# A change to a kernel

A Trainium2 kernel in raw Bass. Each change is traced through the code before it is run; then its result is given, and at the end why.

## The inputs

From the reference program:

~~~python
kernel_name = 'mk_vit_tower_d2_tok_img1024_r4_3e6fa6'
~~~

The reference program's inputs, by name, type and shape:

~~~text
x: float32 [16, 3, 112, 112]
L0_tok_W: float32 [256, 768]
L0_attn_Wq: float32 [256, 256]
L0_attn_Wk: float32 [256, 256]
L0_attn_Wv: float32 [256, 256]
L0_attn_Wb: float32 [256, 4]
L0_attn_conv_q: float32 [4, 256]
L0_attn_conv_k: float32 [4, 256]
L0_attn_conv_v: float32 [4, 256]
L0_attn_g_rms: float32 [64]
L0_attn_Wo: float32 [256, 256]
L0_attn_ln_g: float32 [256]
L0_attn_ln_b: float32 [256]
L0_ffn_wr: float32 [256, 8]
L0_ffn_br: float32 [8]
L0_ffn_w1: float32 [8, 256, 1024]
L0_ffn_b1: float32 [8, 1024]
L0_ffn_w2: float32 [8, 1024, 256]
L0_ffn_b2: float32 [8, 256]
L1_attn_norm_in_w: float32 [256]
L1_attn_conv_w: float32 [256, 1, 4]
L1_attn_conv_b: float32 [256]
L1_attn_q_w: float32 [256, 1024]
L1_attn_k_w: float32 [256, 1024]
L1_attn_v_w: float32 [256, 1024]
L1_attn_out_w: float32 [1024, 256]
L1_attn_alpha_w: float32 [256, 1024]
L1_attn_alpha_b: float32 [1024]
L1_attn_beta_w: float32 [256, 16]
L1_attn_beta_b: float32 [16]
L1_attn_head_norm_w: float32 [16, 64]
L1_attn_u1_w: float32 [256, 64]
L1_attn_u1_b: float32 [64]
L1_attn_u2_w: float32 [64, 256]
L1_attn_u2_b: float32 [256]
L1_attn_ff_norm_w: float32 [256]
L1_attn_ff_w1: float32 [256, 1024]
L1_attn_ff_w3: float32 [256, 1024]
L1_attn_ff_w2: float32 [1024, 256]
L1_ffn_w1: float32 [1024, 256]
L1_ffn_b1: float32 [1024]
L1_ffn_w2: float32 [256, 1024]
L1_ffn_b2: float32 [256]
~~~

## The kernel

This version passes the check below. Parts that the changes do not touch are left out, as marked.

~~~python
import concourse.bass as bass
from concourse import mybir
from contextlib import ExitStack
F32 = mybir.dt.float32
BF16 = mybir.dt.bfloat16
I32 = mybir.dt.int32
E4M3 = mybir.dt.float8e4
E5M10 = mybir.dt.float16
ALU = mybir.AluOpType
ACT = mybir.ActivationFunctionType
AX = mybir.AxisListType
P = 128
B, T, TP = 16, 49, 64
D, KT = 256, 2
BP, HB = B // 2, B // 2
HN = HB * T
PATCH, PK = 768, 6
E, FF, FT = 8, 1024, 8
H0, H1, DH = 4, 16, 64
TAPS = 4
LEVELS = (1, 2, 4, 8, 16, 32)
LAG = 3
NT = 14
BL = 25
NSLOT = 24
# ... lines 26 to 28 left out
for _name, _n in (("convq", 8), ("convk", 8), ("convv", 8), ("g_rms", 1), ("ln_g", 2), ("ln_b", 2),
                  ("norm_in", 2), ("conv_w", 8), ("conv_b", 2), ("alpha_b", 8), ("head_norm", 8),
                  ("u1_b", 1), ("u2_b", 2), ("ff_norm", 2), ("ffn_b1", 8), ("ffn_b2", 2)):
    PAR[_name] = (_at, _n)
# ... lines 33 to 39 stand in the diff
NCON = _at
MASK, _at = {}, 0
for _name, _n in [("strict", T), ("upto", T), ("diag", T)] + [(f"level{h}", NSLOT) for h in LEVELS[:3]]:
    MASK[_name] = (_at, _n)
    _at += _n
NMASK = _at
def tower(nc, patches, tok_w, qkv0_w, wo0, small_w, moe_w1, moe_w2, moe_b1, moe_b2, rows, params, consts, masks,
          qka_w, v_w, out_w, u2_w, ff_w13, ff_w2, ffn_w1, ffn_w2, out):
    ctx = ExitStack()
    with ctx:
        def sb(name, cols, dt=F32):
            return ctx.enter_context(nc.sbuf_tensor(name, [P, cols], dt))
        def sem(name):
            return ctx.enter_context(nc.semaphore(name))
# ... lines 54 to 59 left out
        H = sb("H", KT * B * TP)[:, :].rearrange("p (k b t) -> p k b t", k=KT, b=B)
        X = sb("X", KT * B * TP)[:, :].rearrange("p (k b t) -> p k b t", k=KT, b=B)
        Y = sb("Y", KT * B * TP)[:, :].rearrange("p (k b t) -> p k b t", k=KT, b=B)
        work = sb("work", 4 * B * TP)
        WK = work[:, :].rearrange("p (s b t) -> p s b t", s=4, b=B)
        XC, SQ = WK[:, 0:2], WK[:, 2:4]
        sd = sb("sd", 2 * HN)[:, :].rearrange("p (n b t) -> p n b t", n=2, b=HB)
# ... lines 67 to 70 left out
        beta_tok = sb("beta_tok", P)
# ... lines 72 to 83 left out
        PS = ctx.enter_context(nc.psum_tensor("PS", [P, 8, 512], F32))
        def bank(i, p=slice(0, P)):
            return PS[p, i, 0:HN].rearrange("p (b t) -> p b t", b=HB)
        def c(name):
            return con[:, CON[name][0]:CON[name][0] + CON[name][1]]
        def mask(name):
            return msk[:, MASK[name][0]:MASK[name][0] + MASK[name][1]]
        def pcol(name, j=0, p=slice(0, P)):
            return par[p, PAR[name][0] + j:PAR[name][0] + j + 1]
        def half(x, n, t0=0):
            if len(x.shape) == 3:
                return x[:, HB * n:HB * n + HB, t0:t0 + T]
            return x[:, :, HB * n:HB * n + HB, t0:t0 + T]
        def over(x, k):
            return x.unsqueeze(1).broadcast_to([x.shape[0], k] + list(x.shape[1:]))
        wb0 = small[:, 0:8].rearrange("p (k n) -> p k n", k=2)
        wr = small[:, 8:24].rearrange("p (k n) -> p k n", k=2)
        wb1 = small[:, 24:56].rearrange("p (k n) -> p k n", k=2)
        u1 = small[:, 56:184].rearrange("p (k n) -> p k n", k=2)
        br_rows, bb_rows = row[:, 0:8], row[:, 8:24]
# ... lines 104 to 139 left out
        XP1 = at(S0, KT * B * 52).rearrange("p (k b t) -> p k b t", k=KT, b=B)
        big = B * TP
        NSET, BT = 4, B * T
        K_SET = [at(S0 + 4 * BT * i, BT).rearrange("p (b t) -> p b t", b=B) for i in range(NSET)]
        KQ_SET = [at(S0 + 4 * BT * i + BT, 2 * BT).rearrange("p (c b t) -> p c b t", c=2, b=B) for i in range(NSET)]
        FIRST_SET = [at(S0 + 4 * BT * i, 3 * BT).rearrange("p (x n) -> p x n", x=3)[:, 0:3:2] for i in range(NSET)]
        DECAY_SET = [at(S0 + 4 * BT * i + 3 * BT, BT).rearrange("p (b t) -> p b t", b=B) for i in range(NSET)]
        VW = work[:, 2 * big:4 * big].rearrange("p (k n) -> p k n", k=KT)
        OW = at(S0 + 8200 + 6272, FT * D).rearrange("p (f n) -> p f n", f=FT)
        GW = [at(S0 + 12800 + i * KT * 3 * P, KT * 3 * P).rearrange("p (k c n) -> p k c n", k=KT, c=3) for i in range(2)]
        FW13 = at(S0, KT * 2 * 1024).rearrange("p (k c n) -> p k c n", k=KT, c=2)
        FW2 = at(S0 + 4096, FT * D).rearrange("p (f n) -> p f n", f=FT)
# ... lines 152 to 154 left out
        G1 = at(12544, 3 * B * T).rearrange("p (s n) -> p s n", s=3)
        HQ = at(15544, 4 * B * T // 4).bitcast(E4M3).rearrange("p (s n) -> p s n", s=4)
        YQ = at(18680, 2 * B * T // 2).bitcast(E5M10).rearrange("p (k b t) -> p k b t", k=KT, b=B)
        BQ = at(20248, 1).bitcast(E5M10)
# ... lines 159 to 165 stand in the diff
        zeroed = sem("zeroed")
        fill_ready = sem("fill_ready")
# ... lines 168 to 188 stand in the diff
                        m.then_inc(self.s["mean_summed"], 1)
                spin(10, 7)
                for n in range(2):
                    pe.wait_ge(self.s["squared"], self.v + n + 1)
                    for k in range(KT):
                        for q in range(4):
                            b = HB * n + 2 * q
                            m = nc.tensor.matmul(
                                PS[32 * q:32 * q + 32, 2 + n, 0:2 * T].rearrange("p (b t) -> p b t", b=2),
# ... lines 198 to 222 stand in the diff
            def dve_center(self, dve):
                if self.center:
                    for n in range(2):
                        dve.wait_ge(self.s["mean_summed"], self.vc + n + 1)
                        nc.vector.tensor_tensor(half(XC, n), half(self.src, n), over(bank(n), KT),
                                                ALU.subtract).then_inc(self.s["centred"], 1)
            def dve_invert(self, dve):
                for n in range(2):
                    dve.wait_ge(self.s["rooted"], self.v + n + 1)
# ... lines 232 to 238 stand in the diff
                for n in range(2):
                    nc.vector.tensor_tensor(half(self.dst, n), half(XC, n), over(self.spread(dve, n), KT),
                                            ALU.mult).then_inc(self.s["done"], 1)
        def conv(dve, dst, src, name, c0, bias, s, base):
            nc.vector.tensor_scalar(dst, src[:, :, 3:52], pcol(name, c0 + 3), bias, ALU.mult,
                                    *(() if bias is None else (ALU.add,))).then_inc(s, 1)
            for i, j in enumerate((2, 1, 0)):
                dve.wait_ge(s, base + i + 1)
                nc.vector.scalar_tensor_tensor(dst, src[:, :, j:j + T], pcol(name, c0 + j), dst,
                                               ALU.mult, ALU.add).then_inc(s, 1)
        class Delta:
            s = {n: sem("delta_" + n) for n in (
# ... lines 251 to 254 left out
            def __init__(self, before, nh, A, PT, W, U, DL, OT, NS, TS, root_bias, root_add, eps, gain, OW):
                self.nh, self.S = nh, nh * BP
                self.A, self.PT, self.W, self.U, self.D, self.OT, self.OW = A, PT, W, U, DL, OT, OW
                self.root_bias, self.root_add, self.eps, self.gain = root_bias, root_add, eps, gain
                if TS is not None:
                    self.TSf = TS[0:self.S]
                    self.NS = NS[0:self.S].rearrange("p (t c i) -> p t c i", t=BL, c=2)
                    self.NS4 = NS[0:self.S].rearrange("p (t s j) -> p t s j", t=BL, s=4)
                    self.TS4 = self.TSf.rearrange("p (t x) -> p t x", x=ROW)[:, :, 0:4 * SYS] \
                        .rearrange("p t (s j) -> p t s j", s=4)
                self.Am = A.rearrange("p h b t -> p (h b) t")
                self.Um = U.rearrange("p h b t -> p (h b) t")
                self.before = before.totals() if before else {}
                self.EARLY = 2 if nh > 4 else 0
            def totals(self):
                nh = self.nh
                return dict(sums_turned=1, rooted=2, lengths=self.n_lengths + 2, cols_turned=1, turned_in=self.NGI, a_masked=1,
                            rows_in=self.NGI, unit=2, step=2 * (BL - 1),
# ... lines 273 to 279 stand in the diff
            NGO = len(GROUPS)
            ZT = [work[:, 1024 + 512 * i:1536 + 512 * i].rearrange("p (b v) -> p b v", b=BP) for i in range(2)]
# ... lines 282 to 299 left out
                nc.tensor.transpose(PS[0:self.S, bank_, 0:P], beta_kk[:, 0:self.S], c("ident"))
                nc.tensor.transpose(PS[0:self.S, bank_, P:2 * P], beta_k[:, 0:self.S], c("ident")) \
# ... lines 302 to 411 left out
            def pe_apply(self, pe, between=None):
# ... lines 413 to 424 left out
                for i in range(self.nh + 5):
# ... lines 426 to 460 left out
                    if 0 <= h:
                        self.kept(pe, "delta", h)
                        self.kept(pe, "out", h - 2)
                        for b in range(BP):
                            for cc in range(2):
                                r = self.part(cc)
                                m = nc.tensor.matmul(PS[r, 6 + h % 2, b * DH:(b + 1) * DH],
                                                     self.PT[r, h, b, :], self.D[r, h, b, :], start=True, stop=True)
                        m.then_inc(self.s["out_mm"], 1)
                    if 0 <= i - self.nh - 1 < self.EARLY:
# ... lines 471 to 480 stand in the diff
                self.kept(pe, "out", self.nh - 1)
# ... lines 482 to 492 left out
            def keep_out(self, eng, op, h):
                self.wait(eng, "out_mm", h + 1)
# ... lines 495 to 580 left out
            def __init__(self, *args):
                Delta.__init__(self, *args)
                self.NSw = NS0.rearrange("p (t j) -> p t j", t=BL)
                self.TSf = TS0
                self.TSw = TS0.rearrange("p (t x) -> p t x", t=BL)
# ... lines 586 to 662 left out
        tok_mm, tok_kept = sem("tok_mm"), sem("tok_kept")
        ln_a = Norm(H, X, "eps5")
# ... lines 665 to 668 left out
        v0_turned, v0_kept = sem("v0_turned"), sem("v0_kept")
        pairs0_mm, pairs0_kept = sem("pairs0_mm"), sem("pairs0_kept")
        delta0 = WideDelta(None, H0, A0, PT0, W0, U0, D0, OT0, None, None, c("eps6"), None, 1e-5,
                       lambda j: pcol("g_rms"), WO0)
        wo_kept = sem("wo_kept")
        ln_b = Norm(Y, Y, "eps5")
        aff, res0 = sem("ln_affine"), sem("residual0")
        ln_c = Norm(H, X, "eps5")
        sc_mm, sc_step, ranks_mm, x_turned, x_kept, cleared, scattered = [sem("route_" + x) for x in (
            "scores", "step", "ranks", "turned", "x_kept", "cleared", "scattered")]
        gathered = [sem(f"answers_gathered{i}") for i in range(BP // 2)]
        stored = [sem(f"answers_stored{i}") for i in range(2)]
        xs_loaded = [sem(f"rows_loaded{i}") for i in range(NT)]
# ... lines 682 to 689 stand in the diff
        lv_mm, lv_kept, lv_act, lv_moving, lv_keys, lv_ends = [
            sem("level_" + x) for x in ("mm", "kept", "kept_act", "moving", "keys", "ends")]
        delta1 = Delta(delta0, H1, A1, PT1, W1, U1, D1, OT1, NS1, TS1, 0.0, 1e-6, 1e-6,
                       lambda j: pcol("head_norm", j), OW)
        gate_mm, gate_act = sem("gate_mm"), sem("gate_act")
        ow_kept = sem("ow_kept")
        rms_ff = Norm(X, None, "eps6", center=False)
        rff = sem("rms_ff_out")
        ff_mm, ff_silu, ff_g, ff_down, ff_res = [sem("ff_" + x) for x in ("mm", "silu", "gated", "down", "res")]
# ... lines 699 to 706 stand in the diff
            if h == 32:
                return x[:, :, 17:T].unsqueeze(2)
# ... lines 709 to 719 left out
        TURNED = 7 * (FT // 2 - 1) + LAG + 2
# ... lines 721 to 803 left out
        def keep_answers(dve, j):
# ... lines 805 to 807 left out
            nc.vector.tensor_tensor(YS[:, j % 2], PS[:, 2 + j % 2, 0:D], MB2[j % NW], ALU.add).then_inc(y_kept, 1)
# ... lines 809 to 816 stand in the diff
                             (small[:, :], small_w), (u2[:, :], u2_w), (row[:, :], rows)):
                sp.dma_start(dst, src).then_inc(loads["consts"], 16)
            sp.dma_start(QW, qkv0_w).then_inc(loads["qkv0"], 16)
            sp.dma_start(WO0, wo0).then_inc(loads["wo0"], 16)
# ... lines 821 to 866 left out
        def _(pool):
# ... lines 868 to 891 left out
            def older_keys(g, k):
# ... lines 893 to 914 left out
                nc.gpsimd.tensor_tensor(e1, e1, e0, ALU.mult).then_inc(lv_ends, 1)
            pool.wait_ge(silu1, 2)
            for tau in range(N_STEPS):
# ... lines 918 to 922 left out
                if tau == TURNED:
                    pool.wait_ge(lv_mm, unit[FT - NSET + 1, 6] + 1)
                    delta1.pool_clear(pool)
# ... lines 926 to 934 stand in the diff
            for u in range(12):
                act.wait_ge(proj0, u + 1)
                nc.scalar.activation(CV[:, u // 2, HB * (u % 2):HB * (u % 2) + HB, 3:52], bank(4 + u % 4),
# ... lines 938 to 943 left out
            for j in range(6):
                act.wait_ge(conv0, 4 * (j + 1))
                x = dst0[j][:, :, 0:T]
                nc.scalar.activation(x, x, ACT.Silu).then_inc(silu0, 1)
# ... lines 948 to 960 left out
            for j in range(NT):
# ... lines 962 to 964 left out
                for f in range(FT):
                    if f % 4 == 0:
# ... lines 967 to 984 stand in the diff
                nc.scalar.activation(W1[:, b, n * 512:(n + 1) * 512], PS[:, value_bank(u), :], ACT.Copy).then_inc(v1_kept, 1)
            def keep_piece(g, u):
                cc, n = u // 2, u % 2
                dst = (KQ_SET[g % NSET][:, 1], K_SET[g % NSET], DECAY_SET[g % NSET])[cc]
                src = bank(piece[g, u] % 3)
# ... lines 990 to 995 left out
                if cc < 2:
                    nc.scalar.activation(half(dst, n), src, ACT.Copy).then_inc(g_copied, 1)
# ... lines 998 to 1000 left out
            def keep_level(g, k):
                pb = 4 + 2 * (g % 2)
                act.wait_ge(lv_mm, unit[g, k] + 1)
                src = PS[:, pb:pb + 2, :].rearrange("p h (m s) -> p h m s", s=32)
                dst = AP1[:, 2 * g:2 * g + 2].rearrange("p h b c t -> p h (b c) t")
# ... lines 1006 to 1019 left out
            for tau in range(N_STEPS):
                for x in range(2):
# ... lines 1022 to 1025 left out
                        if k >= 4:
                            keep_level(g, k)
# ... lines 1028 to 1034 stand in the diff
                act.wait_ge(gate_mm, 3 + u)
                nc.scalar.activation(half(Y[:, u // 2], u % 2), bank(4 + u), ACT.Sigmoid,
                                     bias=pcol("u2_b", u // 2)).then_inc(gate_act, 1)
# ... lines 1038 to 1041 left out
            for g in range(delta1.NGO):
# ... lines 1043 to 1047 left out
                if g == 4:
                    nc.scalar.activation(root[:, 0:1], c("ones")[:, 0:1], ACT.Sigmoid)
                delta1.act_out(act, g)
# ... lines 1051 to 1057 stand in the diff
                    if f >= 3:
# ... lines 1059 to 1064 stand in the diff
                if f >= 4:
                    act.wait_ge(l_down, f - 3)
                nc.scalar.activation(HQ[:, f % 4].rearrange("p (n x) -> p n x", n=2),
                                     PS[:, 4 + 2 * (f % 2):6 + 2 * (f % 2), 0:HN], ACT.Relu,
                                     bias=pcol("ffn_b1", f), saturate=False).then_inc(l_quant, 1)
            act.wait_ge(bq_step, 2)
            for v in range(4):
                k, n = v // 2, v % 2
                act.wait_ge(l_down, FT + v)
                nc.scalar.activation(YQ[:, k, HB * n:HB * n + HB], bank(v), ACT.Identity,
                                     bias=pcol("ffn_b2", k)).then_inc(l_kept, 1)
# ... lines 1076 to 1092 stand in the diff
                pe.wait_ge(Norm.s["done"], ln_a.vc + n + 1)
                if u >= 4:
# ... lines 1095 to 1140 left out
            for n in range(2):
                delta0.pe_rows(pe, n)
            delta0.pe_cols(pe, 5)
            delta0.wait(pe, "rows_in", 2)
# ... lines 1145 to 1152 stand in the diff
                    m = nc.tensor.matmul(PS[:, 4, b * E:(b + 1) * E],
                                         X[:, k, 2 * b:2 * b + 2].rearrange("p b t -> p (b t)"), wr[:, k],
# ... lines 1155 to 1174 left out
                    m = nc.tensor.transpose(PS[:, j % 2, k * P:(k + 1) * P], XS[:, j, k * P:(k + 1) * P], c("ident"))
# ... lines 1176 to 1206 left out
            for b in range(BP):
                if b % 2 == 0:
                    pe.wait_ge(gathered[b // 2], 32)
                if b >= 4:
                    pe.wait_ge(moe_res, b - 3)
# ... lines 1212 to 1232 stand in the diff
                if i >= 3:
                    pe.wait_ge(g_kept, i - 2)
# ... lines 1235 to 1245 left out
            def small(g, k):
# ... lines 1247 to 1261 left out
                for pair in range(BP):
                    for hd in range(2):
                        r = slice(DH * hd, DH * hd + DH)
                        for b in (2 * pair, 2 * pair + 1):
# ... lines 1266 to 1268 left out
                            else:
                                v = later(moving[r, :, b], LEVELS[k - 1])
                                o = o[:, pair * 64:pair * 64 + 64].rearrange("p (c s) -> p c s", c=2)
# ... lines 1272 to 1278 stand in the diff
                b, n = u // 2, u % 2
                if u >= V_TAIL + 4:
# ... lines 1281 to 1285 left out
            for tau in range(N_STEPS):
                for x in range(2):
# ... lines 1288 to 1291 left out
                        small(g, k)
                    for g, u in pieces(x, tau):
# ... lines 1294 to 1300 stand in the diff
                    delta1.wait(pe, "rooted", 2)
# ... lines 1302 to 1307 stand in the diff
            pe.wait_ge(v1_kept, V_TAIL)
            for g in range(delta1.NGI):
                if g == 3:
                    delta1.wait(pe, "lengths", delta1.n_lengths + 1)
# ... lines 1312 to 1314 left out
            def gate(u):
                nc.tensor.matmul(bank(4 + u), u2[0:DH, (u // 2) * P:(u // 2 + 1) * P], sd[0:DH, u % 2],
                                 start=True, stop=True).then_inc(gate_mm, 1)
            def ahead(g):
# ... lines 1319 to 1321 left out
                if g == 5:
                    pe.wait_ge(v1_kept, 2 * BP)
                    pe.wait_ge(gate_act, 2)
# ... lines 1325 to 1328 left out
            def gate_between(i):
                if i == 3:
                    pe.wait_ge(gate_act, 6)
            delta1.pe_out(pe, ahead)
# ... lines 1333 to 1339 stand in the diff
                for n in range(2):
                    if f:
                        pe.wait_ge(ff_g, 2 * (f - 1) + n + 1)
                    for cc in range(2):
                        for k in range(KT):
                            m = nc.tensor.matmul(bank(4 + 2 * n + cc), FW13[:, k, cc, f * P:(f + 1) * P],
                                                 half(SQ[:, k], n), start=(k == 0), stop=(k == KT - 1))
# ... lines 1347 to 1364 stand in the diff
            def l_up(f):
                if f >= 2:
# ... lines 1367 to 1386 left out
        def _(dve):
# ... lines 1388 to 1398 left out
            nc.vector.tensor_copy(ss[:, 0:HB, 0:T], bank(4)).then_inc(qk_done, 1)
# ... lines 1400 to 1402 left out
            for u in range(4):
                g, q_ = u // 2, u % 2
                dve.wait_ge(pairs0_mm, u + 1)
                src = PS[:, 2 * (u % 2):2 * (u % 2) + 2, 0:8 * T].rearrange("p h (b c t) -> p h b c t", b=4, c=2)
                for cc, (dst, name) in enumerate(((A0, "strict"), (PT0, "upto"))):
                    m = mask(name).unsqueeze(1).unsqueeze(1).broadcast_to([P, 2, 4, T])
                    nc.vector.copy_predicated(dst[:, 2 * g:2 * g + 2, 4 * q_:4 * q_ + 4, :], m, src[:, :, :, cc]) \
                        .then_inc(pairs0_kept, 1)
            delta0.dve_lengths(dve)
# ... lines 1412 to 1419 stand in the diff
            for n in range(2):
                for k in range(KT):
                    y = half(Y[:, k], n)
                    dve.wait_ge(Norm.s["done"], ln_b.vc + n + 1)
                    nc.vector.tensor_scalar(y, y, pcol("ln_g", k), pcol("ln_b", k), ALU.mult, ALU.add).then_inc(aff, 1)
                dve.wait_ge(aff, 2 * (n + 1))
                nc.vector.tensor_tensor(half(H, n), half(H, n), half(Y, n), ALU.add).then_inc(res0, 1)
# ... lines 1427 to 1443 left out
            for b in range(BP):
                dve.wait_ge(y_turned, b + 1)
                h = H[:, :, 2 * b:2 * b + 2, 0:T]
# ... lines 1447 to 1468 stand in the diff
                dve.wait_ge(lv_mm, unit[g, 0] + 1)
                src = PS[:, pb:pb + 2, 0:HN].rearrange("p h (b t) -> p h b t", b=BP)
                mk = mask("diag").unsqueeze(1).unsqueeze(1).broadcast_to([P, 2, BP, T])
                nc.vector.copy_predicated(PT1[:, 2 * g:2 * g + 2], mk, src).then_inc(lv_kept, 1)
            def keep_level(g, k):
                pb, h = 4 + 2 * (g % 2), LEVELS[k - 1]
                dve.wait_ge(lv_mm, unit[g, k] + 1)
                src = PS[:, pb:pb + 2, :].rearrange("p h (m s) -> p (h m) s", s=32)[:, :, 0:NSLOT]
                src = src.rearrange("p m (n i) -> p m n i", i=h)
                mk = over(mask(f"level{h}").rearrange("p (n i) -> p n i", i=h), 32)
                dst = blocks(AP1[:, 2 * g:2 * g + 2].rearrange("p h b c t -> p (h b c) t"), h)[:, :, :, 1]
                nc.vector.copy_predicated(dst, mk, src).then_inc(lv_kept, 1)
# ... lines 1481 to 1505 left out
            for tau in range(N_STEPS):
# ... lines 1507 to 1516 left out
                        later_moving(g, k + 1)
# ... lines 1518 to 1534 stand in the diff
            for n in range(2):
                scale = rms_ff.spread(dve, n)
                for k in range(KT):
                    nc.vector.scalar_tensor_tensor(half(SQ[:, k], n), half(X[:, k], n), pcol("ff_norm", k),
                                                   scale, ALU.mult, ALU.mult).then_inc(rff, 1)
            for f in range(FT):
                for n in range(2):
# ... lines 1542 to 1547 stand in the diff
                    b2c = par[:, PAR["ffn_b2"][0]:PAR["ffn_b2"][0] + 2]
                    nc.vector.tensor_copy(BQ, b2c).then_inc(bq_step, 1)
# ... lines 1550 to 1561 stand in the diff
                b = slice(HB * n, HB * n + HB)
                dve.wait_ge(l_kept, v + 1)
                nc.vector.tensor_tensor(RES[:, k, b], half(H[:, k], n), YQ[:, k, b], ALU.add).then_inc(fin, 1)
# ... lines 1565 to 1570 left out
def _constants(np):
    c = np.zeros((P, NCON), np.float32)
    def put(name, x, rows=P):
        c[:rows, CON[name][0]:CON[name][0] + CON[name][1]] = x
    r = np.arange(P)
    put("mean", 1.0 / D)
    put("pick", np.arange(62)[None] == 30 + r[:, None] // DH)
    put("ident", np.eye(P))
# ... lines 1579 to 1584 stand in the diff
    put("valid", valid)
    put("first", (r % TP < BL)[:, None])
    put("second", ((r % TP >= BL) & (r % TP < T))[:, None])
# ... lines 1588 to 1602 left out
def kernel(**inputs):
# ... lines 1604 to 1609 left out
    patches = a["x"].reshape(B, 3, n, side, n, side).transpose(1, 3, 5, 0, 2, 4).reshape(PATCH, B * T)
# ... lines 1611 to 1624 left out
    consts, masks = _constants(np)
# ... lines 1626 to 1628 left out
        "patches": _tiles(np, patches, PK), "tok_w": _tiles(np, a["L0_tok_W"].T, PK),
        "qkv0_w": np.concatenate([_tiles(np, a["L0_attn_W" + k], KT) for k in "qkv"], axis=2),
        "wo0": _tiles(np, a["L0_attn_Wo"], KT), "small_w": small,
# ... lines 1632 to 1637 left out
        "out_w": _tiles(np, a["L1_attn_out_w"], FT), "u2_w": u2,
# ... lines 1639 to 1644 left out
    for name, x in arrays.items():
        x = np.ascontiguousarray(x)
        maps["in_" + name] = x
        args.append(nc.dram_tensor("in_" + name, x.shape, mybir.dt.from_np(x.dtype), kind="ExternalInput").ap())
# ... lines 1649 to 1652 left out
~~~

## The check

Each version is built for the chip and then run in the instruction-level simulator with its race detector on. The run must end, and the outputs must be finite and agree with the reference within bounds. A version can fail by a data race, a semaphore race, a deadlock, NaN or inf, wrong values, a read of memory that it has not written, or a refusal by the build. The simulator fills memory that was never written with NaN and refuses most reads of bytes that still belong to an earlier tile.

## Change 1, to the kernel above

~~~diff
--- before.py
+++ after.py
@@ -33,7 +33,7 @@
     _at += _n
 NPAR = _at
 CON, _at = {}, 0
-for _name, _n in (("mean", P), ("pick", 62), ("ident", P), ("tie", E), ("eps5", 1), ("eps6", 1),
+for _name, _n in (("mean", P), ("pick", 62), ("ident", P), ("tie", E), ("eps5", 1), ("eps6", 1), ("eps11", 1),
                   ("ones", P), ("upto_rows", P), ("valid", 1), ("first", 1), ("second", 1), ("pad_rows", B // 2), ("sizes", 7), ("tiles", 14)):
     CON[_name] = (_at, _n)
     _at += _n
@@ -159,7 +159,7 @@
         RES = at(20256, KT * B * T).rearrange("p (k b t) -> p k b t", k=KT, b=B)
         fill = sb("fill", P)[:, :].bitcast(BF16)
         loads = {n: sem("loaded_" + n) for n in (
-            "patches0", "patches1", "patches2", "consts", "qkv0", "wo0", "v1", "out_w", "ff13", "ff2", "ffn1", "ffn2")}
+            "patches0", "patches1", "patches2", "patches3", "patches4", "patches5", "consts", "qkv0", "wo0", "v1", "out_w", "ff13", "ff2", "ffn1", "ffn2")}
         w_loaded = [sem(f"expert_loaded{i}") for i in range(NW)]
         g_loaded = [sem(f"heads_loaded{i}") for i in range(2)]
         out_stored = sem("out_stored")
@@ -168,21 +168,26 @@
         def spin(n, i):
             for _ in range(n):
                 nc.tensor.matmul(PS[:, i, 0:2 * P], fill[:, 0:P], fill, start=True, stop=True)
+        def table_ahead(func):
+            nc.scalar.activation(sd[:, 1, HB - 1, T - 1:T], fill[:, 0:1], func)
         class Norm:
             s = {n: sem("norm_" + n) for n in
                  ("mean_summed", "centred", "squared", "var_summed", "rooted", "inverted", "spread", "done")}
             quarters = [sd[:, n, 0:2] for n in range(2)]
+            twin_quarters = [sd[:, n, 2:4] for n in range(2)]
+            twin_rooted, twin_inverted, twin_spread = [sem("twin_" + x) for x in ("rooted", "inverted", "spread")]
             count, centres = 0, 0
-            def __init__(self, src, dst, eps, center=True):
+            def __init__(self, src, dst, eps, center=True, twin=False):
+                self.twin, self.spread_bank = twin, 5 if twin else 2
                 self.src, self.dst, self.eps, self.center = src, dst, eps, center
                 self.v, self.vc = Norm.count, Norm.centres
                 Norm.count += 2
                 Norm.centres += 2 * center
             def pe(self, pe, wait, spare, n_spin=16):
                 spin(n_spin, spare)
-                wait(pe)
                 if self.center:
                     for n in range(2):
+                        wait(pe, n)
                         for k in range(KT):
                             m = nc.tensor.matmul(bank(n), c("mean"), half(self.src[:, k], n),
                                                  start=(k == 0), stop=(k == KT - 1))
@@ -198,25 +203,34 @@
                                 c("mean")[:, 0:32], SQ[:, k, b:b + 2, 0:T], start=(k == 0), stop=(k == KT - 1))
                     m.then_inc(self.s["var_summed"], 1)
                 spin(4, 7)
+                if self.twin:
+                    for n in range(2):
+                        pe.wait_ge(self.twin_inverted, n + 1)
+                        self.spread_out(n, self.twin_quarters[n]).then_inc(self.twin_spread, 1)
                 for n in range(2):
                     pe.wait_ge(self.s["inverted"], self.v + n + 1)
-                    for q in range(4):
-                        m = nc.tensor.matmul(
-                            PS[:, 2 + n, 2 * T * q:2 * T * (q + 1)].rearrange("p (b t) -> p b t", b=2),
-                            c("ident")[:, 32 * q:32 * q + 1].broadcast_to([P, P]), self.quarters[n],
-                            start=True, stop=True)
-                    m.then_inc(self.s["spread"], 1)
-                spin(10, 7)
+                    self.spread_out(self.spread_bank + n, self.quarters[n]).then_inc(self.s["spread"], 1)
+                spin(6, 7)
+            def spread_out(self, i, quarters):
+                for q in range(4):
+                    m = nc.tensor.matmul(PS[:, i, 2 * T * q:2 * T * (q + 1)].rearrange("p (b t) -> p b t", b=2),
+                                         c("ident")[:, 32 * q:32 * q + 1].broadcast_to([P, P]), quarters,
+                                         start=True, stop=True)
+                return m
             def act(self, act, wait=None):
-                if wait is not None:
-                    wait(act)
                 for n in range(2):
+                    if wait is not None:
+                        wait(act, n)
                     if self.center:
                         act.wait_ge(self.s["centred"], self.vc + n + 1)
                     nc.scalar.activation(half(SQ, n), half(XC if self.center else self.src, n),
                                          ACT.Square).then_inc(self.s["squared"], 1)
                 for n in range(2):
                     act.wait_ge(self.s["var_summed"], self.v + n + 1)
+                    if self.twin:
+                        nc.scalar.activation(self.twin_quarters[n],
+                                             PS[:, 2 + n, 0:2 * T].rearrange("p (b t) -> p b t", b=2), ACT.Sqrt,
+                                             bias=c("eps11"), scale=1.0 + 1e-6).then_inc(self.twin_rooted, 1)
                     nc.scalar.activation(self.quarters[n],
                                          PS[:, 2 + n, 0:2 * T].rearrange("p (b t) -> p b t", b=2), ACT.Sqrt,
                                          bias=c(self.eps)).then_inc(self.s["rooted"], 1)
@@ -232,7 +246,7 @@
                     nc.vector.reciprocal(self.quarters[n], self.quarters[n]).then_inc(self.s["inverted"], 1)
             def spread(self, dve, n):
                 dve.wait_ge(self.s["spread"], self.v + n + 1)
-                return bank(2 + n)
+                return bank(self.spread_bank + n)
             def dve(self, dve):
                 self.dve_center(dve)
                 self.dve_invert(dve)
@@ -273,7 +287,7 @@
                             turned_out=self.NGO, u_kept=self.NU, d1_mm=nh, d1_kept=nh, z_mm=nh,
                             z_kept=nh, w_kept=nh, delta_mm=nh, delta_even=nh // 2, delta_odd=nh // 2, out_mm=nh,
                             out_even=nh // 2, out_odd=nh // 2, squared=nh // 2, y_step=nh, y_rooted=nh // 2, y_inv=nh // 2,
-                            y_done=nh // 2, y_turned=nh, y_kept=nh, proj_mm=nh // 2)
+                            y_done=nh // 2, y_turned=nh, y_kept=nh, proj_mm=4)
             def wait(self, eng, name, value):
                 eng.wait_ge(self.s[name], self.before.get(name, 0) + value)
             NGI = (T - 1) // 4
@@ -471,10 +485,11 @@
                         turn(i - self.nh - 1)
                 def project(f):
                     self.wait(pe, "y_kept", 2 * (f + 1))
-                    for u in range(4):
+                    for u in (0, 2, 1, 3):
                         m = nc.tensor.matmul(bank(4 + u), self.OW[:, f, (u // 2) * P:(u // 2 + 1) * P],
                                              half(self.OT[:, f], u % 2), start=(f == 0), stop=(f == n - 1))
-                    m.then_inc(self.s["proj_mm"], 1)
+                        if f == n - 1:
+                            m.then_inc(self.s["proj_mm"], 1)
                 for j in range(self.EARLY, 2):
                     turn(j)
                 self.kept(pe, "out", self.nh - 2)
@@ -682,8 +697,7 @@
         xt_mm, xt_kept, up_mm, gelu, down_mm, y_kept, y_turned, moe_res = [
             sem("moe_" + x) for x in ("rows_turned", "rows_kept", "up", "gelu", "down", "kept",
                                       "turned", "res")]
-        ln_d = Norm(H, X, "eps5")
-        rms_in = Norm(X, None, "eps6", center=False)
+        ln_d = Norm(H, X, "eps5", twin=True)
         cvw, conv1, silu1 = sem("conv1_in"), sem("conv1"), sem("silu1")
         b1_mm, b1_added, b1_kept, v1_mm, v1_kept = sem("beta1_mm"), sem("beta1_added"), sem("beta1_kept"), sem("v1_mm"), sem("v1_kept")
         g_mm, g_copied, g_kept, g_sum, ss_kept = [sem("g_" + x) for x in ("mm", "copied", "kept", "summed", "sums_kept")]
@@ -699,8 +713,8 @@
         ln_e = Norm(H, X, "eps5")
         wq_kept, bq_step, l_mm, l_quant, l_down, l_kept, fin = [
             sem("ffn_" + x) for x in ("wq", "bq", "mm", "quantized", "down", "kept", "fin")]
-        def wait_on(s, v):
-            return lambda eng: eng.wait_ge(s, v)
+        def wait_half(s, *values):
+            return lambda eng, n: eng.wait_ge(s, values[n])
         def blocks(x, h):
             return x[:, :, 1:T].rearrange("p b (n two i) -> p b n two i", two=2, i=h)
         def later(x, h):
@@ -809,8 +823,8 @@
         block = ctx.enter_context(nc.Block())
         @block.sync
         def _(sp):
-            for i in range(3):
-                k = slice(PK // 3 * i, PK // 3 * (i + 1))
+            for i in range(PK):
+                k = slice(i, i + 1)
                 sp.dma_start(TW[:, k], tok_w[:, k]).then_inc(loads[f"patches{i}"], 16)
                 sp.dma_start(XP[:, k], patches[:, k]).then_inc(loads[f"patches{i}"], 16)
             for dst, src in ((par[:, :], params), (con[:, :], consts), (msk[:, :], masks),
@@ -926,9 +940,11 @@
             delta1.pool_apply(pool)
         @block.scalar
         def _(act):
+            act.wait_ge(fill_ready, 2)
+            table_ahead(ACT.Sqrt)
             act.wait_ge(loads["consts"], 96)
-            for u in range(4):
-                act.wait_ge(tok_mm, u + 1)
+            for i, u in enumerate((0, 2, 1, 3)):
+                act.wait_ge(tok_mm, i + 1)
                 nc.scalar.activation(half(H[:, u // 2], u % 2), bank(u), ACT.Copy).then_inc(tok_kept, 1)
             ln_a.act(act)
             act.wait_ge(zeroed, 2)
@@ -967,18 +983,12 @@
                         act.wait_ge(up_mm, 2 * j + f // 4 + 1)
                     nc.scalar.activation(G[:, j % 2, f], PS[:, 4 + 2 * (j % 2) + f // 4, (f % 4) * P:(f % 4 + 1) * P],
                                          ACT.Gelu, bias=MB1[j % NW][:, f:f + 1]).then_inc(gelu, 1)
+            table_ahead(ACT.Sqrt)
             ln_d.act(act)
-            rms_in.act(act, wait_on(Norm.s["done"], ln_d.vc + 2))
-            for n in range(2):
-                act.wait_ge(gate_mm, n + 1)
-                act.wait_ge(Norm.s["spread"], rms_in.v + n + 1)
-                nc.scalar.activation(sd[0:DH, n], bank(5 + n, slice(0, DH)), ACT.Silu,
-                                     bias=pcol("u1_b", 0, slice(0, DH))).then_inc(gate_act, 1)
             for k in range(KT):
                 act.wait_ge(conv1, 4 * (k + 1))
                 nc.scalar.activation(Y[:, k, :, 0:T], Y[:, k, :, 0:T], ACT.Silu).then_inc(silu1, 1)
-            act.wait_ge(b1_added, 1)
-            nc.scalar.activation(beta_tok[:, :], beta_tok[:, :], ACT.Sigmoid).then_inc(b1_kept, 1)
+            act.wait_ge(Norm.s["done"], ln_d.vc + 2)
             def keep_value(u):
                 b, n = u // 2, u % 2
                 act.wait_ge(v1_mm, u + 1)
@@ -1028,7 +1038,14 @@
                     for g, u in pieces(x, tau):
                         keep_piece(g, u)
                 if tau == TURNED:
+                    act.wait_ge(b1_added, 1)
+                    nc.scalar.activation(beta_tok[:, :], beta_tok[:, :], ACT.Sigmoid).then_inc(b1_kept, 1)
                     delta1.act_roots(act, 3)
+                if tau == TURNED + 1:
+                    for n in range(2):
+                        act.wait_ge(gate_mm, n + 1)
+                        nc.scalar.activation(sd[0:DH, n], bank(1 + n, slice(0, DH)), ACT.Silu,
+                                             bias=pcol("u1_b", 0, slice(0, DH))).then_inc(gate_act, 1)
                 if 0 <= tau - TURNED - 1 < V_TAIL:
                     keep_value(tau - TURNED - 1)
             def keep_gate(u):
@@ -1051,7 +1068,7 @@
                 if g == 4:
                     keep_gate(0)
             delta1.act_apply(act, gate_between)
-            rms_ff.act(act, wait_on(ow_kept, 8))
+            rms_ff.act(act, wait_half(ow_kept, 4, 8))
             for f in range(FT):
                 for n in range(2):
                     act.wait_ge(ff_mm, 2 * f + n + 1)
@@ -1059,6 +1076,7 @@
                         act.wait_ge(ff_down, f - 2)
                     nc.scalar.activation(G1[:, f % 3, n * HN:(n + 1) * HN], PS[:, 4 + 2 * n, 0:HN], ACT.Silu) \
                         .then_inc(ff_silu, 1)
+            table_ahead(ACT.Sqrt)
             ln_e.act(act)
             for f in range(FT):
                 act.wait_ge(l_mm, f + 1)
@@ -1076,17 +1094,16 @@
         @block.tensor
         def _(pe):
             pe.wait_ge(fill_ready, 2)
-            spin(30, 7)
+            spin(16, 7)
             for k in range(PK):
-                if k % (PK // 3) == 0:
-                    pe.wait_ge(loads[f"patches{k // (PK // 3)}"], 32)
-                for u in range(4):
+                pe.wait_ge(loads[f"patches{k}"], 32)
+                for u in (0, 2, 1, 3):
                     m = nc.tensor.matmul(PS[:, u, 0:HN], TW[:, k, (u // 2) * P:(u // 2 + 1) * P],
                                          XP[:, k, (u % 2) * HN:(u % 2) * HN + HN], start=(k == 0), stop=(k == PK - 1))
                     if k == PK - 1:
                         m.then_inc(tok_mm, 1)
             pe.wait_ge(loads["consts"], 96)
-            ln_a.pe(pe, wait_on(tok_kept, 4), 7, 0)
+            ln_a.pe(pe, wait_half(tok_kept, 2, 4), 7, 0)
             pe.wait_ge(loads["qkv0"], 16)
             for u in range(12):
                 j, n = u // 2, u % 2
@@ -1145,8 +1162,8 @@
             delta0.pe_out(pe)
             pe.wait_ge(loads["wo0"], 16)
             delta0.pe_apply(pe)
-            ln_b.pe(pe, wait_on(wo_kept, 4), 0)
-            ln_c.pe(pe, wait_on(res0, 2), 7, 50)
+            ln_b.pe(pe, wait_half(wo_kept, 2, 4), 0, 4)
+            ln_c.pe(pe, wait_half(res0, 1, 2), 7, 16)
             pe.wait_ge(Norm.s["done"], ln_c.vc + 2)
             for b in range(BP):
                 for k in range(KT):
@@ -1212,21 +1229,9 @@
                 for k in range(KT):
                     m = nc.tensor.transpose(PS[:, 4 + b % 4, k * P:(k + 1) * P], YG[:, b, k * P:(k + 1) * P], c("ident"))
                 m.then_inc(y_turned, 1)
-            ln_d.pe(pe, wait_on(moe_res, BP), 0, 10)
-            rms_in.pe(pe, wait_on(Norm.s["done"], ln_d.vc + 2), 7, 50)
-            for n in range(2):
-                for k in range(KT):
-                    m = nc.tensor.matmul(bank(5 + n, slice(0, DH)), u1[:, k], half(X[:, k], n),
-                                         start=(k == 0), stop=(k == KT - 1))
-                m.then_inc(gate_mm, 1)
+            ln_d.pe(pe, wait_half(moe_res, BP // 2, BP), 0, 0)
             spin(40, 7)
             pe.wait_ge(silu1, 2)
-            for b in range(BP):
-                for k in range(KT):
-                    m = nc.tensor.matmul(PS[:, 0, b * H1:(b + 1) * H1],
-                                         Y[:, k, 2 * b:2 * b + 2].rearrange("p b t -> p (b t)"), wb1[:, k],
-                                         start=(k == 0), stop=(k == KT - 1))
-            m.then_inc(b1_mm, 1)
             def project(g, u):
                 i = piece[g, u]
                 pe.wait_ge(g_loaded[g % 2], 16 * (g // 2 + 1))
@@ -1272,7 +1277,6 @@
                                 o = o[:, :, 0:slots_of(LEVELS[k - 1])].rearrange("p c (n i) -> p c n i", n=v.shape[2])
                             m = nc.tensor.matmul(o, K[r, b, :], v, start=True, stop=True)
                 m.then_inc(lv_mm, 1)
-            pe.wait_ge(b1_added, 1)
             for u in range(6):
                 project(0, u)
             def value(u):
@@ -1294,7 +1298,20 @@
                         project(g, u)
                     if tau >= 7 * (FT // 2 - 1) + LAG:
                         pe.wait_ge(g_kept, len(piece))
+                if tau == TURNED - 1:
+                    for b in range(BP):
+                        for k in range(KT):
+                            m = nc.tensor.matmul(PS[:, 0, b * H1:(b + 1) * H1],
+                                                 Y[:, k, 2 * b:2 * b + 2].rearrange("p b t -> p (b t)"), wb1[:, k],
+                                                 start=(k == 0), stop=(k == KT - 1))
+                    m.then_inc(b1_mm, 1)
                 if tau == TURNED:
+                    pe.wait_ge(Norm.s["done"], ln_d.vc + 2)
+                    for n in range(2):
+                        for k in range(KT):
+                            m = nc.tensor.matmul(bank(1 + n, slice(0, DH)), u1[:, k], half(X[:, k], n),
+                                                 start=(k == 0), stop=(k == KT - 1))
+                        m.then_inc(gate_mm, 1)
                     pe.wait_ge(ss_kept, 1)
                     delta1.pe_sums(pe, 3)
                 if tau == TURNED + 3:
@@ -1302,6 +1319,10 @@
                     delta1.pe_cols(pe, 3)
                 if 0 <= tau - TURNED - 1 < V_TAIL:
                     pe.wait_ge(loads["v1"], 16)
+                    if tau == TURNED + 1:
+                        pe.wait_ge(b1_added, 1)
+                    else:
+                        pe.wait_ge(gate_act, tau - TURNED - 1)
                     value(tau - TURNED - 1)
             pe.wait_ge(lv_kept, len(kept_by_dve))
             pe.wait_ge(lv_act, len(kept_by_act) - 1)
@@ -1333,7 +1354,7 @@
             gate(3)
             pe.wait_ge(loads["out_w"], 16)
             delta1.pe_apply(pe, gate_between)
-            rms_ff.pe(pe, wait_on(ow_kept, 8), 0, 30)
+            rms_ff.pe(pe, None, 0, 8)
             pe.wait_ge(loads["ff13"], 16)
             pe.wait_ge(rff, 4)
             def ff_up(f):
@@ -1347,18 +1368,19 @@
                     m.then_inc(ff_mm, 1)
             def ff_dn(f):
                 pe.wait_ge(ff_g, 2 * f + 2)
-                for v in range(4):
+                for v in (0, 2, 1, 3):
                     m = nc.tensor.matmul(PS[:, v, 0:HN], FW2[:, f, (v // 2) * P:(v // 2 + 1) * P],
                                          G1[:, f % 3, (v % 2) * HN:(v % 2) * HN + HN],
                                          start=(f == 0), stop=(f == FT - 1))
-                m.then_inc(ff_down, 1)
+                    if v == 3 or f == FT - 1 and v == 2:
+                        m.then_inc(ff_down, 1)
             pe.wait_ge(loads["ff2"], 16)
             for f in range(FT):
                 ff_up(f)
                 if f:
                     ff_dn(f - 1)
             ff_dn(FT - 1)
-            ln_e.pe(pe, wait_on(ff_res, 4), 7, 20)
+            ln_e.pe(pe, wait_half(ff_res, 3, 4), 7, 8)
             pe.wait_ge(loads["ffn1"], 16)
             pe.wait_ge(wq_kept, 1)
             pe.wait_ge(Norm.s["done"], ln_e.vc + 2)
@@ -1412,8 +1434,8 @@
             delta0.dve_cols(dve, 5)
             delta0.dve_solve(dve)
             delta0.dve_apply(dve)
-            for u in range(4):
-                delta0.wait(dve, "proj_mm", H0 // 2)
+            for i, u in enumerate((0, 2, 1, 3)):
+                delta0.wait(dve, "proj_mm", i + 1)
                 nc.vector.tensor_tensor(half(Y[:, u // 2], u % 2), bank(4 + u), half(X[:, u // 2], u % 2), ALU.add) \
                     .then_inc(wo_kept, 1)
             ln_b.dve(dve)
@@ -1447,22 +1469,23 @@
                 nc.vector.tensor_tensor(
                     h, h, PS[:, 4 + b % 4, 0:D].rearrange("p (k c t) -> p k c t", k=KT, c=2)[:, :, :, 0:T],
                     ALU.add).then_inc(moe_res, 1)
-            ln_d.dve(dve)
             nc.vector.memset(XP1[:, :, :, 0:3], 0.0).then_inc(cvw, 1)
-            rms_in.dve_invert(dve)
+            ln_d.dve_center(dve)
             for n in range(2):
-                scale = rms_in.spread(dve, n)
+                dve.wait_ge(Norm.twin_rooted, n + 1)
+                nc.vector.reciprocal(ln_d.twin_quarters[n], ln_d.twin_quarters[n]).then_inc(Norm.twin_inverted, 1)
+            ln_d.dve_invert(dve)
+            for n in range(2):
+                dve.wait_ge(Norm.twin_spread, n + 1)
                 for k in range(KT):
-                    nc.vector.scalar_tensor_tensor(XP1[:, k, HB * n:HB * n + HB, 3:52], half(X[:, k], n),
-                                                   pcol("norm_in", k), scale, ALU.mult, ALU.mult).then_inc(cvw, 1)
+                    nc.vector.scalar_tensor_tensor(XP1[:, k, HB * n:HB * n + HB, 3:52], half(XC[:, k], n),
+                                                   pcol("norm_in", k), bank(n), ALU.mult, ALU.mult).then_inc(cvw, 1)
             dve.wait_ge(cvw, 5)
             for k in range(KT):
                 conv(dve, Y[:, k, :, 0:T], XP1[:, k], "conv_w", TAPS * k, pcol("conv_b", k), conv1, 4 * k)
-            dve.wait_ge(b1_mm, 1)
-            nc.vector.tensor_tensor(beta_tok[:, :].rearrange("p (h b) -> p h b", h=H1),
-                                    PS[:, 0, 0:P].rearrange("p (b h) -> p h b", h=H1),
-                                    bb_rows.unsqueeze(2).broadcast_to([P, H1, BP]), ALU.add).then_inc(b1_added, 1)
-            dve.wait_ge(b1_kept, 1)
+            for n in range(2):
+                nc.vector.tensor_tensor(half(X, n), half(XC, n), over(ln_d.spread(dve, n), KT),
+                                        ALU.mult).then_inc(Norm.s["done"], 1)
             dve.wait_ge(zeroed, 10)
             def keep_diagonal(g):
                 pb = 4 + 2 * (g % 2)
@@ -1518,17 +1541,23 @@
                 if tau == TURNED - 1:
                     dve.wait_ge(g_sum, FT)
                     nc.vector.tensor_copy(ss[:, 0:HB, 0:T], bank(3)).then_inc(ss_kept, 1)
+                if tau == TURNED:
+                    dve.wait_ge(b1_mm, 1)
+                    nc.vector.tensor_tensor(beta_tok[:, :].rearrange("p (h b) -> p h b", h=H1),
+                                            PS[:, 0, 0:P].rearrange("p (b h) -> p h b", h=H1),
+                                            bb_rows.unsqueeze(2).broadcast_to([P, H1, BP]), ALU.add).then_inc(b1_added, 1)
                 if tau == TURNED + 1:
+                    dve.wait_ge(b1_kept, 1)
                     delta1.dve_lengths(dve)
                 if tau == TURNED + 4:
                     delta1.dve_cols(dve, 3)
             delta1.dve_solve(dve)
             delta1.dve_apply(dve)
-            delta1.wait(dve, "proj_mm", H1 // 2)
-            for u in range(4):
+            for i, u in enumerate((0, 2, 1, 3)):
                 k, n = u // 2, u % 2
+                delta1.wait(dve, "proj_mm", i + 1)
                 nc.vector.tensor_tensor(half(Y[:, k], n), half(Y[:, k], n), bank(4 + u), ALU.mult).then_inc(ow_kept, 1)
-                dve.wait_ge(ow_kept, 2 * u + 1)
+                dve.wait_ge(ow_kept, 2 * i + 1)
                 nc.vector.tensor_tensor(half(X[:, k], n), half(X[:, k], n), half(Y[:, k], n), ALU.add) \
                     .then_inc(ow_kept, 1)
             rms_ff.dve_invert(dve)
@@ -1542,6 +1571,10 @@
                     dve.wait_ge(ff_silu, 2 * f + n + 1)
                     g_ = G1[:, f % 3, n * HN:(n + 1) * HN]
                     nc.vector.tensor_tensor(g_, g_, PS[:, 5 + 2 * n, 0:HN], ALU.mult).then_inc(ff_g, 1)
+                if f == 1:
+                    for n in range(2):
+                        dve.wait_ge(ow_kept, 4 * (n + 1))
+                        nc.vector.tensor_tensor(half(H, n), half(H, n), half(X, n), ALU.add).then_inc(ff_res, 1)
                 if f == 0:
                     dve.wait_ge(loads["ffn2"], 16)
                     nc.vector.tensor_copy(LQ.rearrange("p f n -> p (f n)"), LW2, saturate=False).then_inc(wq_kept, 1)
@@ -1550,12 +1583,11 @@
                     dve.wait_ge(bq_step, 1)
                     nc.vector.tensor_copy(b2c, BQ).then_inc(bq_step, 1)
             for n in range(2):
-                dve.wait_ge(ff_down, FT)
-                nc.vector.tensor_tensor(half(X, n), half(X, n),
+                dve.wait_ge(ff_down, FT + n)
+                dve.wait_ge(ff_res, n + 1)
+                nc.vector.tensor_tensor(half(H, n), half(H, n),
                                         PS[:, n:n + 3:2, 0:HN].rearrange("p k (b t) -> p k b t", b=HB), ALU.add) \
                     .then_inc(ff_res, 1)
-                dve.wait_ge(ff_res, 2 * n + 1)
-                nc.vector.tensor_tensor(half(H, n), half(H, n), half(X, n), ALU.add).then_inc(ff_res, 1)
             ln_e.dve(dve)
             for v in range(4):
                 k, n = v // 2, v % 2
@@ -1579,6 +1611,7 @@
     put("tie", E - np.arange(E))
     put("eps5", 1e-5)
     put("eps6", 1e-6)
+    put("eps11", 1e-11)
     put("ones", 1.0)
     put("upto_rows", r[:, None] <= r[None])
     valid = (r % TP < T)[:, None]
~~~

### Trace

1. The hunks, in order.
- Constants: `eps11` adds one column to `con` and is filled with 1e-11.
- Loads: `patches3..5` semaphores; one load pair per k.
- `table_ahead`: ACT writes `sd[:, 1, 7, 48:49]` from `fill`.
- `Norm`: twin quarters `sd[:, n, 2:4]`, twin semaphores, `spread_bank` 5 or 2. `wait(pe)` moves under `if self.center`, once per half. The tail spin shrinks from 10 to 6.
- `proj_mm`: total 4, incremented on the last f only, u order 0,2,1,3.
- `rms_in` is removed and `ln_d` becomes a twin. `wait_on` becomes `wait_half`.
- ACT, PE, DVE: token order 0,2,1,3; the beta1 and gate work moves to TURNED-1..TURNED+1, in banks 0, 1 and 2.
- `ff_down`: FT+1 increments. `ff_res`: H+=X at f==1, then H+=PS.
- `rms_ff.pe(pe, None, 0, 8)` and `rms_ff.act(..., wait_half(ow_kept, 4, 8))`.

2. Token path. Loads: for each k, two DMAs of 16 each meet `loads[f"patches{k}"], 32`, which is the full count. PE increments `tok_mm` for u=0,2,1,3, and ACT waits i+1 in the same order. `tok_kept` 2 means banks 0 and 2 are drained, which is half n=0. `ln_a` then writes the mean into bank 0, and bank 1 after 4. Closed.

3. `table_ahead`. Is `fill` written before the read? `act.wait_ge(fill_ready, 2)` is the wait PE uses too. Its destination, batch 7, column 48, is outside quarters 0:2 and 2:4. The use before `ln_e` follows ACT's waits on `ff_mm`. The Trainium skill says matmuls complete in program order, so `gate(3)`, which reads `sd` earlier on PE, has finished. Closed.

4. Twin arithmetic. With X = XC/sqrt(var+1e-5), the RMS of X with 1e-6 gives XC/sqrt(var(1+1e-6)+1e-11). The code has `bias=c("eps11"), scale=1.0 + 1e-6`. The values agree.

5. Twin banks. Variance sits in banks 2 and 3, twin spread goes to banks 0 and 1, and main spread to 5 and 6. The means in banks 0 and 1 were read by `centred`, which precedes squared, var_summed, twin_rooted and twin_inverted. Banks 5 and 6 held `y_turned` data; PE has waited `moe_res` 8 in the mean loop. `XP1` reads banks 0 and 1 before conv1 and silu1, and PE waits `silu1, 2` before `project(0, u)`. Closed.

6. Late read of banks 5 and 6: DVE forms X after conv, while PE level work uses banks 4 to 7. ACT waits `Norm.s["done"], ln_d.vc + 2` before its loop of `keep_piece`, so the pieces that level matmuls consume are copied only after X is formed. The waits at the head of `small` are left out, but its key operands come from those pieces. No fault shows.

7. The moved beta1 and gate work. TURNED = 7·3+3+2 = 26. PE at tau 24 and 25 waits `g_kept, len(piece)`, then writes bank 0 at 25. DVE adds at 26, ACT applies the sigmoid at 26, and DVE waits `b1_kept` at 27. Gate matmuls at 26 use banks 1 and 2, and ACT drains them at 27. The value waits are b1_added, then gate_act 1, then 2. A fourth value would wait for gate_act 3 too early; `V_TAIL` is on a line left out, so nothing is concluded there.

8. `proj_mm`. `if f == n - 1` yields four increments, matching `proj_mm=4`; DVE waits i+1 and reads bank 4+u for u=0,2,1,3. In delta0, `wo_kept` 2 covers u=0,2 (half 0) and 4 covers all. `ln_b.pe` spins in bank 0 first, waits 2, then 4, and only afterwards reaches `spin(10, 7)`. Bank 7 (u=3) has been read by then. Closed for `ln_b`.

9. The same question for `rms_ff`: what holds back `spin(10, 7)`? That call stands at method level, after `if self.center:`, so it runs for `center=False` as well. Before the change, `wait(pe)` was unconditional, and `rms_ff` passed `ow_kept` 8, so bank 7 was drained first. Now `rms_ff = Norm(X, None, "eps6", center=False)` skips the block and the call passes `None`. No wait stands in `pe` before `spin(10, 7)`; the first is `pe.wait_ge(self.s["squared"], self.v + n + 1)` after it.

10. PE order: the last `project` writes banks 4, 6, 5, 7 with proj_mm 1..4; then 8 spins in bank 0; then 10 matmuls into `PS[:, 7, 0:256]` with start=True. DVE order: wait 1, bank 4 multiply, X add; wait 2, bank 6, add; wait 3, bank 5, add; wait 4, then `bank(4 + u)` with u=3, bank 7, columns 0:392. Columns 0:256 overlap on all partitions. The DVE read is ordered after project's u=3 matmul by proj_mm, but nothing orders it before the spins.

11. Could another wait close it? Lines 482 to 492, the end of `pe_apply`, are left out, yet `pe_apply` is shared and `ow_kept` is not a Delta semaphore; the printed `gate_between` waits only for `gate_act, 6`, at i == 3. DVE's bank 7 read is what produces `ow_kept` 7, and no printed PE wait on it remains. Eight 256-column spins are also much shorter than the six preceding DVE operations, so the overwrite normally comes first. The Trainium skill further says that two engines in the same bank and quadrant at once raise a collision.

12. Remaining: `rms_ff.act` waits 4 and 8 match two increments per u, so X halves are ready. `ff_down` is 8 after v=0,2 of f=7 and 9 after v=1,3; DVE waits FT+n. `ff_res` is 1,2 at f==1, then 3,4, matching `wait_half(ff_res, 3, 4)`. `ln_e`'s early spin in bank 7 follows the `ff_g` 16 wait. All close.

13. Weighing: the dropped `ow_kept` wait leaves PE's bank 7 spins unordered against DVE's gate multiply of u=3. It exists on every schedule, and the race detector would meet it before any comparison of outputs. Wrong values would be its consequence. The forecast is a data race on PSUM bank 7.

Verdict before the run: it fails with a data race (chance of passing: 5 in 100).

### Result

The version failed with a data race.

~~~text
PsumBankConflict: PSUM bank conflict (core 0): DVE READ(PS) and the earlier PE WRITE(PS) both use PSUM bank 7, partitions 0-31, and nothing orders them: the earlier instruction is PE instruction #4606 and engine DVE is only synchronized with PE instructions through #4588.
Prior Instruction I-7138 :  PE Matmult out=[dt.float32@PS_set+3584:[[4096, 128], [1, 256]]] in=[dt.bfloat16@fill_set:[[256, 128], [1, 256]], dt.bfloat16@fill_set:[[256, 128], [1, 128]]] start_tensor_calc=True stop_tensor_calc=True tile_size=(128, 128) tile_position=(0, 0) 
Current Instruction I-8447 : DVE TensorTensor wait:S[delta_proj_mm]>=8 out=[dt.float32@Y_set+1536:[[2048, 128], [64, 8], [1, 49]]] in=[dt.float32@Y_set+1536:[[2048, 128], [64, 8], [1, 49]], dt.float32@PS_set+3584:[[4096, 128], [1, 392]]] op=AluOpType.mult  update:S[ow_kept]++1
~~~

## Trying a fix

Steps 9 to 11 found this. PE #4588 is the u=3 projection, #4589 to #4596 the bank 0 spins, #4606 the last of `spin(10, 7)`; DVE's `delta_proj_mm>=8` read stays unordered. Spinning in `spare` when uncentred supplies the separation and keeps half 0's early start.

~~~diff
--- before.py
+++ after.py
@@ -193,5 +193,5 @@
                                                  start=(k == 0), stop=(k == KT - 1))
                         m.then_inc(self.s["mean_summed"], 1)
-                spin(10, 7)
+                spin(10, 7 if self.center else spare)
                 for n in range(2):
                     pe.wait_ge(self.s["squared"], self.v + n + 1)
~~~

For `rms_ff` all 18 early spins use bank 0, where the first eight raised no conflict. `spin(4, 7)` follows `squared` for half 1, which ACT raises only after `ow_kept` 8, so DVE has left bank 7. Centred norms and all counts are unchanged. The risk is a hidden fault: ACT writes half 0 of `SQ` after `ow_kept` 4, while u=1 and 3 may still read `OT`, whose placement is left out, and the feed-forward part has not run yet. Chance of passing: 83 in 100.

The patched version passed the check.

The run confirms that moving the ten uncentred spins to bank 0 removes the conflict; the patched version was not run on a chip. The patch cures the fault, adds no wait, keeps the half-by-half start, and gives up only bank 7 for those spins. Another place to mend is the call: a PE wait on `ow_kept` 8 before it would also order bank 7, but hold back PE's variance sums of half 0 (not run). The forecast's worry over `OT` guessed at a left-out placement, and the pass shows no fault there.

## Why change 1 failed

Work by two engines on one PSUM bank and quadrant must be ordered, as the message says: "nothing orders them". `proj_mm` orders DVE's read after the projection only; nothing holds the ten bank 7 spins back until that read is done. The unconditional `wait(pe)` on `ow_kept` 8 did so before the change.

A chip could return wrong results: the Trainium skill's page on PSUM says that simultaneous access raises `PSUM_COLLISION` with wrong reads, and a spin that lands earlier replaces columns 0 to 255 of the projection (not run).

The trace in hindsight. The forecast was right. Step 9 decided it: "No wait stands in `pe` before `spin(10, 7)`", and steps 10 and 11 followed the write to the u=3 read. The patched version keeps the change's `ff_dn` order and its `ff_down` and `ff_res` counts, so its pass supports step 12 for this check.

Step 11 noted that lines 482 to 492 are left out; the reported lack of order settles that they hold no wait for this read. Its claim that the spins normally come first is an estimate; the message calls the PE write earlier, but chip timing was not run. Step 6 rested partly on left-out lines and step 7 on an unprinted `V_TAIL`; the patched version, which keeps those lines, settles for this check that neither brings a fault.

To carry over. When a wait moves inside a conditional, take each caller for which the condition is false and check that what still runs after it, dummy matmuls included, is still ordered by some wait against other engines' conflicting accesses to the same memory; in PSUM that means the same bank and quadrant.
